# A change to a kernel

A Trainium2 kernel in raw Bass. Each change is traced through the code before it is run; then its result is given, and at the end why.

## The inputs

The reference program's inputs, by name, type and shape:

~~~text
x: float32 [128, 32, 512]
itok_B_0_15: int32 [128]
itok_B_3_7: int32 [128]
itok_B_2_6: int32 [128]
itok_B_0_7: int32 [128]
itok_B_2182_4065: int32 [128]
_lenS: int32 [128]
L0_cond_weights: float32 [16, 32, 32]
L1_cond_A: float32 [8, 512, 16]
L1_cond_B: float32 [8, 16, 512]
L2_cond_W_gate: float32 [1376, 512]
L2_cond_W_up: float32 [1376, 512]
L2_cond_W_down: float32 [512, 1376]
L2_cond_A_gate: float32 [1, 16, 16, 512]
L2_cond_B_gate: float32 [1, 16, 1376, 16]
L2_cond_A_up: float32 [1, 16, 16, 512]
L2_cond_B_up: float32 [1, 16, 1376, 16]
L2_cond_A_down: float32 [1, 16, 16, 1376]
L2_cond_B_down: float32 [1, 16, 512, 16]
L3_cond_W_sess: float32 [8, 32, 64]
L3_cond_b_sess: float32 [8, 64]
L3_cond_W2: float32 [64, 32]
L3_cond_b2: float32 [32]
~~~

## The kernel

This version passes the check below. Parts that the changes do not touch are left out, as marked.

~~~python
BATCH, CH, T = 128, 32, 512
P = 128
NBG = P // CH
G = BATCH // NBG
KH = T // P
F = 1376
FC = -(-F // P)
FLAST = F - (FC - 1) * P
RK = 16
NA1, NA2, NS = 8, 16, 8
HID = 64
BLOCKS = [(0, 512), (512, 512), (1024, F - 1024)]
BROW = 2 * F + T
AGU, AGD = 2 * KH * RK, FC * RK
WGU, WALL = 2 * KH * len(BLOCKS), 2 * KH * len(BLOCKS) + FC
FQ = 16
FP = F // FQ
def build(nc, bass, mybir, x, c0, c1, c2, c3, seqlen, chans, W0, A1, B1, Wg, Wu, Wd, Ag, Bg, Au, Bu,
          Ad, Bd, W3, b3, W2, b2, out):
    from contextlib import ExitStack
    F32, R32, I32, I16 = mybir.dt.float32, mybir.dt.float32r, mybir.dt.int32, mybir.dt.int16
    ALU, ACT = mybir.AluOpType, mybir.ActivationFunctionType
    ctx = ExitStack()
    with ctx:
        ctx.enter_context(nc.allow_non_contiguous_dma(reason="small tables, once"))
        def sb(name, shape, dt):
            return ctx.enter_context(nc.sbuf_tensor(name, shape, dt))
        def sem(name):
            return ctx.enter_context(nc.semaphore(name))
        def f(ap):
            return ap.bitcast(F32)
# ... lines 32 to 54 left out
        ag1r, ag1 = sb("ag1r", [P, NBG, KH * RK], F32), sb("ag1", [P, KH, P], R32)
# ... lines 56 to 70 left out
        SIDE = P // 2
        at_late = nc.sbuf_base
        gh, gl = (sb(n, [P, 2, T], R32) for n in ("gh", "gl"))
        graw = sb("graw", [P, 2, T], F32)
        x1row, x1h, x1l = graw[:, 1, :], gh[:, 1, :], gl[:, 1, :]
        x3raw = sb("x3raw", [P, T], F32)
        agdr, agd = sb("agdr", [P, NBG, AGD], F32), wdh[:, :, T:T + P]
        ath, atl = (sb(n, [P, 2, 512], R32) for n in ("ath", "atl"))
        def at(place):
            here = [place]
            def alloc(name, shape, dt):
                n = 4
                for s in shape[1:]:
                    n *= s
                t = nc.alloc_sbuf_tensor_at(name, shape, dt, offset=here[0])
                here[0] += -(-n // 32) * 32
                return t
            return alloc
# ... lines 89 to 115 left out
        scr_a1 = nc.dram_tensor("scr_a1", [NA1, P, KH * RK], F32, kind="Internal").ap()
        scr_a2 = nc.dram_tensor("scr_a2", [NA2, P, AGU + AGD], F32, kind="Internal").ap()
        scr_b1 = nc.dram_tensor("scr_b1", [NA1, RK, T], F32, kind="Internal").ap()
        scr_b2 = nc.dram_tensor("scr_b2", [NA2, RK, BROW], F32, kind="Internal").ap()
        bank = [ctx.enter_context(nc.psum_tensor(f"bank{i}", [P, 512], F32)) for i in range(8)]
        GATE = [bank[0], bank[2], bank[0]]
        UP = [bank[1], bank[3], bank[1]]
        X, TP, D, M = bank[4], bank[5], bank[6], bank[7]
        HB = [D, TP]
        R, C = bank[2], bank[3]
        HALF = T // 2
        COEF = {"t1": C[:, 0:P], "td": M[:, HALF:HALF + P], "gu": C[:, 0:2 * P]}
        TURNED = {"t1": C[:, P:2 * P], "td": TP[:, 0:P], "gu": C[:, 2 * P:4 * P]}
        d_small, d_tables, d_idx, d_an = sem("d_small"), sem("d_tables"), sem("d_idx"), sem("d_an")
        d_nbg, d_nbu, d_nbd, d_nb1 = (sem(f"d_{n}") for n in ("nbg", "nbu", "nbd", "nb1"))
        d_nwg, d_nwu, d_nwd = sem("d_nwg"), sem("d_nwu"), sem("d_nwd")
        d_scr, d_scr_b2 = sem("d_scr"), sem("d_scr_b2")
        d_x, d_w0, d_ag1, d_bg1, d_agu = (sem(f"d_{n}") for n in ("x", "w0", "ag1", "bg1", "agu"))
        d_bg2, d_agd, d_w3, d_out = (sem(f"d_{n}") for n in ("bg2", "agd", "w3", "out"))
        s_zero, s_iota, s_ident, s_chain, s_const = (sem(f"s_{n}") for n in ("zero", "iota", "ident", "chain", "const"))
        s_tb, s_eb, s_ta, s_ea, s_tw, s_wh, s_wl = (sem(f"s_{n}") for n in ("tb", "eb", "ta", "ea", "tw", "wh", "wl"))
        s_w2h = sem("s_w2h")
        s_pbg, s_pbu, s_pbd, s_pb1 = (sem(f"s_{n}") for n in ("pbg", "pbu", "pbd", "pb1"))
        s_xh, s_xl, s_w0i, s_w0h, s_w0l = (sem(f"s_{n}") for n in ("xh", "xl", "w0i", "w0h", "w0l"))
        s_ag1h, s_ag1l, s_aguh, s_agul, s_agdh, s_agdl = (sem(f"s_{n}") for n in ("ag1h", "ag1l", "aguh", "agul", "agdh", "agdl"))
        s_w3h, s_w3l, s_meta = sem("s_w3h"), sem("s_w3l"), sem("s_meta")
        RING = ["bgd", "gate0", "up0", "gate1", "up1", "gate2", "up2", "bg1"]
        s_rh = {u: sem(f"s_rh_{u}") for u in RING}
        s_rl = {u: sem(f"s_rl_{u}") for u in RING}
        s_l0, s_l1a, s_l1b, s_ga = (sem(f"s_{n}") for n in ("l0", "l1a", "l1b", "ga"))
        s_x1r, s_tx1, s_x2r, s_tx2, s_pre = (sem(f"s_{n}") for n in ("x1r", "tx1", "x2r", "tx2", "pre"))
        s_gate = [sem(f"s_gate{j}") for j in range(3)]
        s_up = [sem(f"s_up{j}") for j in range(3)]
        s_tr = [sem(f"s_tr{j}") for j in range(3)]
        s_dn = [sem(f"s_dn{j}") for j in range(3)]
        s_x3, s_o = sem("s_x3"), sem("s_o")
        s_h = [sem(f"s_h{j}") for j in range(2)]
        s_x1h, s_x1l, s_x2h, s_x2l = (sem(f"s_{n}") for n in ("x1h", "x1l", "x2h", "x2l"))
        s_tm, s_sum, s_tt, s_hh, s_tms, s_ts = ({c: sem(f"s_{n}_{c}") for c in ts}
                                                for n in ("tm", "sum", "tt", "hh", "tms", "ts"))
        s_sil = [sem(f"s_sil{j}") for j in range(3)]
        s_mul = [sem(f"s_mul{j}") for j in range(3)]
        s_ath = [sem(f"s_ath{j}") for j in range(3)]
        s_atl = [sem(f"s_atl{j}") for j in range(3)]
        s_x3r, s_x3h, s_x3l = sem("s_x3r"), sem("s_x3h"), sem("s_x3l")
        s_gelu = [sem(f"s_gelu{j}") for j in range(2)]
        s_gh = [sem(f"s_gh{j}") for j in range(2)]
        s_gl = [sem(f"s_gl{j}") for j in range(2)]
        s_f1, s_f2, s_f3 = sem("s_f1"), sem("s_f2"), sem("s_f3")
        def seen(eng, s, count):
            if not (isinstance(count, int) and count == 0):
                eng.wait_ge(s, count)
        ring_src = {"bg1": (bg1, 0, 512), "bgd": (bg2, 2 * F, 512)}
        for j, (f0, n) in enumerate(BLOCKS):
            ring_src[f"gate{j}"] = (bg2, f0, n)
            ring_src[f"up{j}"] = (bg2, F + f0, n)
        def ring_free(eng, u, g):
            i = RING.index(u)
            if u == "bgd":
                eng.wait_ge(s_up[2], g + 1)
            elif u == "gate0":
                eng.wait_ge(s_l1b, g + 1)
            elif u == "up0":
                seen(eng, s_x3, g)
            elif u == "bg1":
                seen(eng, s_gate[2], g + 1)
            else:
                j = int(u[-1])
                eng.wait_ge((s_gate if u.startswith("gate") else s_up)[j - 1], g + 1)
        def ring_views(u):
            src, o, n = ring_src[u]
            i = RING.index(u) % 2
            return src[:, o:o + n], ringh[:, i, 0:n], ringl[:, i, 0:n]
        def ring_loaded(eng, u, g):
            if u == "bg1":
                eng.wait_ge(d_bg1, 64 * (g + 2))
            else:
                eng.wait_ge(d_bg2, 64 * (g + 1))
        def ring_count(u, g):
            return g + 2 if u == "bg1" else g + 1
        def loop(eng, step):
            step(0, False, True)
            with eng.Fori(0, (G - 2) // 2) as pair:
                step(pair * 2 + 1, True, True)
                step(pair * 2 + 2, True, True)
            step(G - 1, True, False)
        DOWN_UNITS = range(WGU, WGU + 5), range(WGU + 5, WALL)
        def weight_bank(w):
            return bank[w % 8] if w < WGU else bank[(4, 6, 7)[(w - WGU) % 3]]
        def weight_out(w, low):
            src = weight_bank(w)
            if w < WGU:
                t, k, j = w // 12, (w % 12) // 3, w % 3
                f0, n = BLOCKS[j]
                return (wguh, wgul)[low][:, k, t * F + f0:t * F + f0 + n], src[:, 0:n]
            c = w - WGU
            n = P if c < FC - 1 else FLAST
            return (wdh, wdl)[low][0:n, c, 0:T], src[0:n, :]
        def parts(split):
            v = split[:].rearrange("p k (b c r) -> p c k b r", b=NBG, c=2)
            return v[:, 0], v[:, 1]
        def stack_before(eng, c, n, alone=False):
            if c == "t1":
                seen(eng, s_ts["gu"], n)
            elif c == "td":
                eng.wait_ge(s_ts["gu"], n + 1) if alone else eng.wait_ge(s_ts["t1"], n + 2)
            else:
                eng.wait_ge(s_ts["t1"], 1) if alone else eng.wait_ge(s_ts["td"], n)
        x_rows = x.rearrange("b c t -> (b c) t")
        out_rows = out.rearrange("b c t -> (b c) t")
        block = ctx.enter_context(nc.Block())
        @block.sync
        def _(sp):
            for dst, src, done in ((nbg, Bg, d_nbg), (nbu, Bu, d_nbu)):
                v = src[0].rearrange("a (p q) r -> p a (q r)", q=FQ)
                sp.dma_start(dst[0:80], v[0:80]).then_inc(done, 16)
                sp.dma_start(dst[80:FP], v[80:FP]).then_inc(done, 16)
            sp.dma_start(nbd[:], Bd[0].rearrange("a (p q) r -> p a (q r)", q=KH)).then_inc(d_nbd, 16)
            sp.dma_start(nb1[:], A1.rearrange("a (p q) r -> p a (q r)", q=KH)).then_inc(d_nb1, 16)
            sp.dma_start(na1[:], B1.rearrange("a r h -> (a r) h")).then_inc(d_an, 16)
            for dst, src in ((nag, Ag), (nau, Au), (nad, Ad)):
                sp.dma_start(dst[:], src[0].rearrange("(s a) r h -> (a r) s h", s=2)).then_inc(d_an, 16)
            for i, c in enumerate((c0, c1, c2, c3)):
                sp.dma_start(idx[i:i + 1, :], c.rearrange("(o b) -> o b", o=1)).then_inc(d_idx, 16)
            for dst, src, done in ((nwg, Wg, d_nwg), (nwu, Wu, d_nwu)):
                n = (FC - 1) * P
                sp.dma_start(dst[:, 0:FC - 1, :], src[0:n, :].rearrange("(c p) h -> p c h", p=P)).then_inc(done, 16)
                sp.dma_start(dst[0:FLAST, FC - 1, :], src[n:F, :]).then_inc(done, 16)
            sp.wait_ge(d_idx, 64)
            sp.wait_ge(s_zero, 3)
            def chosen(row, n, k):
                return [sp.value_load(idx[row:row + 1, bass.ds(NBG * n + b, 1)], min_val=0, max_val=k - 1)
                        for b in range(NBG)]
            def twice(rows):
                return rows.broadcast_to([2, RK, rows.shape[2]])
            def load_x(n):
                seen(sp, s_xh, n)
                seen(sp, s_xl, n)
                sp.dma_start(xraw[:], x_rows[bass.ds(n * P, P), :]).then_inc(d_x, 16)
            def load_w0(n):
                v = chosen(0, n, 16)
                seen(sp, s_w0i, n)
                for b in range(NBG):
                    q = slice(CH * b, CH * b + CH)
                    sp.dma_start(w0raw[q, q], W0[bass.ds(v[b], 1)].rearrange("a c d -> (a c) d")).then_inc(d_w0, 16)
            def load_rank1(n):
                v = chosen(1, n, NA1)
                seen(sp, s_ag1l, n)
                for b in range(NBG):
                    sp.dma_start(ag1r[:, b, :], scr_a1[bass.ds(v[b], 1)].rearrange("a p n -> (a p) n")).then_inc(d_ag1, 16)
                seen(sp, s_rl["bg1"], n)
                for b in range(NBG):
                    sp.dma_start(bg1[CH * b:CH * b + CH, :], twice(scr_b1[bass.ds(v[b], 1)])).then_inc(d_bg1, 16)
            def load_agu(v, n):
                seen(sp, s_agul, n)
                for b in range(NBG):
                    sp.dma_start(agur[:, b, :], scr_a2[bass.ds(v[b], 1), :, 0:AGU].rearrange("a p n -> (a p) n")).then_inc(d_agu, 16)
            def load_agd(v, n):
                seen(sp, s_agdl, n)
                for b in range(NBG):
                    sp.dma_start(agdr[:, b, :], scr_a2[bass.ds(v[b], 1), :, AGU:AGU + AGD].rearrange("a p n -> (a p) n")).then_inc(d_agd, 16)
            def load_bg2(v, n):
                seen(sp, s_rl["bgd"], n)
                for b in range(NBG):
                    sp.dma_start(bg2[CH * b:CH * b + CH, :], twice(scr_b2[bass.ds(v[b], 1)])).then_inc(d_bg2, 16)
            def load_w3(g):
                v = chosen(3, g, NS)
                seen(sp, s_w3l, g)
                for b in range(NBG):
                    for rows in (CH * b, (CH * b + P // 2) % P):
                        sp.dma_start(w3raw[rows:rows + CH, HID * b:HID * b + HID],
                                     W3[bass.ds(v[b], 1)].rearrange("a c d -> (a c) d")).then_inc(d_w3, 16)
            def store(g, count):
                sp.wait_ge(s_f3, count)
                sp.dma_start(out_rows[bass.ds(g * P, P), :], x3raw[:]).then_inc(d_out, 16)
# ... lines 291 to 296 left out
            sp.dma_start(scr_b1[:], rows1[:]).then_inc(d_scr, 16)
            sp.dma_start(scr_b2[0:8], rows2[:, 0, :]).then_inc(d_scr_b2, 16)
            sp.wait_ge(d_scr, 48)
            sp.wait_ge(s_tw, WGU)
            load_rank1(0)
            sp.dma_start(scr_b2[8:16], rows2[:, 1, :]).then_inc(d_scr_b2, 16)
            v0 = chosen(2, 0, NA2)
            load_agu(v0, 0)
            sp.wait_ge(d_scr_b2, 32)
            load_bg2(v0, 0)
            sp.wait_ge(s_l1a, 1)
            sp.dma_start(nwd[:], Wd.rearrange("(c p) f -> p c f", p=P)).then_inc(d_nwd, 16)
            def step(g, prev, nxt):
                if nxt:
                    load_x(g + 1)
                    load_w0(g + 1)
                    load_rank1(g + 1)
                load_w3(g)
                if nxt:
                    v = chosen(2, g + 1, NA2)
                    load_agu(v, g + 1)
                    if not prev:
                        sp.wait_ge(s_tw, WALL)
                        load_agd(v0, 0)
                    load_agd(v, g + 1)
                if prev:
                    store(g - 1, g)
                if nxt:
                    load_bg2(v, g + 1)
# ... lines 326 to 329 left out
        def _(pool):
# ... lines 331 to 345 left out
            def low(dst, src, high, s):
                nc.gpsimd.tensor_tensor(dst, src, f(high), ALU.subtract).then_inc(s, 1)
            def ring_low(u, g):
                ring_loaded(pool, u, g)
                pool.wait_ge(s_rh[u], ring_count(u, g))
                src, h, l = ring_views(u)
                low(l, src, h, s_rl[u])
            def x_low(n):
                pool.wait_ge(s_xh, n + 1)
                low(xsl[:], xraw[:], xsh[:], s_xl)
            def w0_plus(n):
                pool.wait_ge(d_w0, 64 * (n + 1))
                seen(pool, s_w0l, n)
                nc.gpsimd.tensor_tensor(w0i[:], w0raw[:], ident[:], ALU.add).then_inc(s_w0i, 1)
            def w0_low(n):
                pool.wait_ge(s_w0i, n + 1)
                pool.wait_ge(s_w0h, n + 1)
                low(w0l[:], w0i[:], w0h[:], s_w0l)
            def gathered_low(dst, raw, s_high, s_low, n):
                pool.wait_ge(s_high, n + 1)
                high, lo = parts(dst)
                nc.gpsimd.tensor_tensor(lo, raw[:].rearrange("p b (k r) -> p k b r", r=RK), f(high),
                                        ALU.subtract).then_inc(s_low, 1)
# ... lines 369 to 373 left out
            gathered_low(agu, agur, s_aguh, s_agul, 0)
            def step(g, prev, nxt):
                ring_low("gate0", g)
                ring_low("up0", g)
                ring_low("gate1", g)
                ring_low("up1", g)
                if nxt:
                    w0_plus(g + 1)
                ring_low("gate2", g)
                if nxt:
                    w0_low(g + 1)
                    x_low(g + 1)
                ring_low("up2", g)
                if nxt:
                    gathered_low(ag1, ag1r, s_ag1h, s_ag1l, g + 1)
                gathered_low(agd, agdr, s_agdh, s_agdl, g)
                if nxt:
                    ring_low("bg1", g)
                    gathered_low(agu, agur, s_aguh, s_agul, g + 1)
                ring_low("bgd", g)
            loop(pool, step)
        @block.scalar
        def _(act):
# ... lines 397 to 410 left out
            for u in range(11):
# ... lines 412 to 432 left out
                last.then_inc(s_ea, 1)
            def weights_high(units):
                for w in units:
                    act.wait_ge(s_tw, w + 1)
                    dst, src = weight_out(w, 0)
                    nc.scalar.copy(dst, src).then_inc(s_wh, 1)
            weights_high(range(WGU))
            def copy(dst, src, s):
                nc.scalar.activation(dst, src, ACT.Copy).then_inc(s, 1)
            def ring_high(u, g):
                ring_loaded(act, u, g)
                ring_free(act, u, g)
                src, h, _ = ring_views(u)
                copy(h, src, s_rh[u])
            def x_high(n):
                act.wait_ge(d_x, 16 * (n + 1))
                if isinstance(n, int) and n <= 1:
                    seen(act, s_l0, n)
                else:
                    act.wait_ge(s_h[1], n - 1)
                copy(xsh[:], xraw[:], s_xh)
            def w0_high(n):
                act.wait_ge(s_w0i, n + 1)
                seen(act, s_l0, n)
                copy(w0h[:], w0i[:], s_w0h)
            def gathered_high(dst, raw, d, used, s, n):
                act.wait_ge(d, 64 * (n + 1))
                seen(act, used, n)
                copy(parts(dst)[0], raw[:].rearrange("p b (k r) -> p k b r", r=RK), s)
            def stack_high(c, k, alone=False):
                act.wait_ge(s_tt[c], k + 1)
                stack_before(act, c, k, alone)
                n = ts[c].shape[1]
                copy(hh[:, 0:n], TURNED[c], s_hh[c])
            def x1_high(n):
                act.wait_ge(s_tx1, n + 1)
                copy(x1h, X[:], s_x1h)
            def x2_high(n):
                act.wait_ge(s_tx2, n + 1)
                copy(x2h[:], X[:], s_x2h)
            x_high(0)
            w0_high(0)
            x1_high(0)
            gathered_high(ag1, ag1r, d_ag1, s_l1a, s_ag1h, 0)
            ring_loaded(act, "bg1", -1)
            first_bg1, first_slot, _ = ring_views("bg1")
            copy(first_slot, first_bg1, s_rh["bg1"])
            stack_high("t1", 0)
            gathered_high(agu, agur, d_agu, s_ga, s_aguh, 0)
            x2_high(0)
            def silu(j, g):
                act.wait_ge(s_gate[j], g + 1)
                if j:
                    act.wait_ge(s_tr[j - 1], g + 1)
                else:
                    seen(act, s_tr[2], g)
                n = BLOCKS[j][1]
                nc.scalar.activation(sil[:, 0:n], GATE[j][:, 0:n], ACT.Silu).then_inc(s_sil[j], 1)
            def act_high(j, g):
                act.wait_ge(s_tr[j], g + 1)
                if j == 2:
                    act.wait_ge(s_dn[0], g + 1)
                else:
                    seen(act, s_dn[2 if j == 0 else 1], g)
                nf = -(-BLOCKS[j][1] // P) * P
                if j == 2:
                    nc.scalar.activation(ath[:, 0, 0:2 * P], TP[:, 0:2 * P], ACT.Copy)
                    copy(ath[0:FLAST, 0, 2 * P:3 * P], TP[0:FLAST, 2 * P:3 * P], s_ath[j])
                else:
                    copy(ath[:, j, 0:nf], TP[:, 0:nf], s_ath[j])
            def gelu(half, g):
                act.wait_ge(s_h[half], g + 1)
                seen(act, s_f3, g)
                nc.scalar.activation(graw[:, half, :], HB[half][:], ACT.Gelu,
                                     bias=cols[:, 3 + half:4 + half]).then_inc(s_gelu[half], 1)
            def gelu_high(half, g):
                act.wait_ge(s_gelu[half], g + 1)
                seen(act, s_o, g)
                copy(gh[:, half, :], graw[:, half, :], s_gh[half])
            def last_layer_a(g):
                gelu(0, g)
                gelu(1, g)
                gelu_high(0, g)
                gelu_high(1, g)
            def last_layer_b(g):
                act.wait_ge(s_o, g + 1)
                act.wait_ge(s_gl[0], g + 1)
                nc.scalar.activation(graw[:, 0, :], M[:], ACT.Identity, bias=b2col[:, 0:1]).then_inc(s_f1, 1)
            def w3_high(g):
                act.wait_ge(d_w3, 128 * (g + 1))
                act.wait_ge(s_meta, g + 1)
                seen(act, s_h[1], g)
                for half in range(2):
                    o = slice(half * P, half * P + P)
                    last = nc.scalar.activation(w3h[:, o], w3raw[:, o], ACT.Copy, scale=cols[:, half:half + 1])
                last.then_inc(s_w3h, 1)
            def x3_high(g, last):
                act.wait_ge(s_x3r, g + 1)
                act.wait_ge(s_l0, g + 1 if last else g + 2)
                nc.scalar.activation(x3s[0][0:SIDE], x3raw[0:SIDE, :], ACT.Copy)
                copy(x3s[1][SIDE:P], x3raw[SIDE:P, :], s_x3h)
            def step(g, prev, nxt):
                ring_high("gate0", g)
                stack_high("gu", g, not prev)
                ring_high("up0", g)
                if prev:
                    x3_high(g - 1, False)
                silu(0, g)
                ring_high("gate1", g)
                ring_high("up1", g)
                if prev:
                    last_layer_a(g - 1)
                ring_high("gate2", g)
                if nxt:
                    w0_high(g + 1)
                    x_high(g + 1)
                if not prev:
                    act.wait_ge(d_scr_b2, 32)
                    weights_high(DOWN_UNITS[0])
                if prev:
                    nc.scalar.activation(scrap[:], colf[:, 0:1], ACT.Silu)
                silu(1, g)
                if not prev:
                    weights_high(DOWN_UNITS[1])
                ring_high("up2", g)
                if nxt:
                    gathered_high(ag1, ag1r, d_ag1, s_l1a, s_ag1h, g + 1)
                act_high(0, g)
                if prev:
                    last_layer_b(g - 1)
                gathered_high(agd, agdr, d_agd, s_dn[2], s_agdh, g)
                silu(2, g)
                if nxt:
                    ring_high("bg1", g)
                    gathered_high(agu, agur, d_agu, s_ga, s_aguh, g + 1)
                act_high(1, g)
                if nxt:
                    x1_high(g + 1)
                ring_high("bgd", g)
                if nxt:
                    stack_high("t1", g + 1)
                act_high(2, g)
                if nxt:
                    x2_high(g + 1)
                w3_high(g)
                stack_high("td", g, not nxt)
            loop(act, step)
            nc.scalar.activation(scrap[:], colf[:, 0:1], ACT.Gelu)
            x3_high(G - 1, True)
            last_layer_a(G - 1)
            last_layer_b(G - 1)
        @block.vector
        def _(dve):
            chain = [0]
            def link(ins):
                chain[0] += 1
                ins.then_inc(s_chain, 1)
                dve.wait_ge(s_chain, chain[0])
            link(nc.vector.memset(tab2[FLAST:P, :, AGU + AGD - RK:AGU + AGD], 0.0))
            link(nc.vector.memset(mask[:], 0.0))
            for b in range(NBG):
                q = slice(CH * b, CH * b + CH)
                link(nc.vector.memset(mask[q, q], 1.0))
            dve.wait_ge(s_iota, 2)
            dve.wait_ge(s_ident, 2)
            link(nc.vector.tensor_scalar(pidx[:, 1:2], pidx[:, 0:1], CH - 1, None, ALU.bitwise_and))
            link(nc.vector.tensor_scalar(pidx[:, 2:3], pidx[:, 0:1], 4, 1, ALU.logical_shift_right, ALU.bitwise_and))
            link(nc.vector.tensor_copy(colf[:, 0:2], pidx[:, 1:3]))
            link(nc.vector.tensor_scalar(colf[:, 2:3], colf[:, 1:2], -2.0, 1.0, ALU.mult, ALU.add))
            dve.wait_ge(d_nbg, 32)
            nc.vector.tensor_copy(pbg[:].rearrange("p q a r -> p a q r"), nbg[:].rearrange("p a (q r) -> p a q r", r=RK)).then_inc(s_pbg, 1)
            def rank_rows(u):
                dve.wait_ge(s_tb, u + 1)
                src = bank[u % 4]
                if u < 16:
                    t, s, q = u // 8, (u // 4) % 2, u % 4
                    dst = rows2[:, s, t * F:(t + 1) * F].rearrange("p (m q i) -> p q i m", q=4, i=4)[:, q]
                    last = nc.vector.tensor_copy(dst, src[:, 0:4 * FP].rearrange("p (i m) -> p i m", i=4))
                elif u < 18:
                    dst = rows2[:, u - 16, 2 * F:BROW].rearrange("p (m i) -> p i m", i=KH)
                    last = nc.vector.tensor_copy(dst, src[:].rearrange("p (i m) -> p i m", i=KH))
                else:
                    last = nc.vector.tensor_copy(rows1[:].rearrange("p (m i) -> p i m", i=KH),
                                                 src[:].rearrange("p (i m) -> p i m", i=KH))
                last.then_inc(s_eb, 1)
            for u in range(8):
                rank_rows(u)
            dve.wait_ge(d_tables, 16 * 5)
            for b in range(NBG):
                q = slice(CH * b, CH * b + CH)
                for half in range(2):
                    link(nc.vector.tensor_scalar(meta[q, :, half], bcc[q, :].rearrange("p (g b) -> p b g", b=NBG)[:, 2 * half + b % 2],
                                                 colf[q, 0:1], None, ALU.is_gt))
                link(nc.vector.tensor_copy(meta[q, :, 2], bcs[q, :].rearrange("p (g b) -> p b g", b=NBG)[:, b]))
            for half in range(2):
                q = slice(HID * half, HID * half + HID)
                link(nc.vector.tensor_copy(pair[q], bci[q, :].rearrange("p (g s b) -> p g s b", s=2, b=2)[:, :, :, half]))
            for a in range(NS):
                dst = btmp[:] if a else meta[:, :, 3:5]
# ... lines 632 to 638 left out
            link(nc.vector.tensor_tensor(w2l[:], w2raw[:], f(w2h[:]), ALU.subtract))
            def weights_low(units):
                for w in units:
                    dve.wait_ge(s_wh, w + 1)
                    dst, src = weight_out(w, 1)
                    high, _ = weight_out(w, 0)
                    nc.vector.tensor_tensor(dst, src, f(high), ALU.subtract).then_inc(s_wl, 1)
            weights_low(range(WGU))
            def low(dst, src, high, s):
                nc.vector.tensor_tensor(dst, src, f(high), ALU.subtract).then_inc(s, 1)
# ... lines 649 to 663 left out
            def stack(c, k, alone=False):
                dve.wait_ge(s_hh[c], k + 1)
                stack_before(dve, c, k, alone)
                n = ts[c].shape[1]
                nc.vector.tensor_scalar(tms[:, 0:n], TURNED[c], colf[:, 1:2], None, ALU.mult).then_inc(s_tms[c], 1)
                dve.wait_ge(s_tms[c], k + 1)
                nc.vector.scalar_tensor_tensor(out=ts[c][:], in0=f(hh[:, 0:n]), scalar=colf[:, 2:3], in1=tms[:, 0:n],
                                               op0=ALU.mult, op1=ALU.add).then_inc(s_ts[c], 1)
            def add_t1(n):
                add_parts("t1", 1.0, n, s_l1a, "gu", n, "td", max(n - 1, 0) if isinstance(n, int) else n - 1)
            def stack_t1(n):
                if not (isinstance(n, int) and n < 2):
                    dve.wait_ge(s_x3, n - 1)
                stack("t1", n)
            def add_td(g, last):
                if last:
                    add_parts("td", 0.5, g, s_dn[2], "gu", g + 1, "td", g)
                else:
                    add_parts("td", 0.5, g, s_dn[2], "t1", g + 2, "t1", g + 2)
            def stack_td(g, last):
                dve.wait_ge(s_l1b, g + 1 if last else g + 2)
                stack("td", g, last)
            def add_gu(n, first):
                add_parts("gu", 0.5, n, s_ga, "t1" if first else "td", 1 if first else n, "gu", n)
            def stack_gu(n, first):
                seen(dve, s_up[2], n)
                stack("gu", n, first)
            def x1_row(n):
                dve.wait_ge(s_l0, n + 1)
                if not (isinstance(n, int) and n < 2):
                    dve.wait_ge(s_f3, n - 1)
                nc.vector.tensor_copy(x1row, R[:]).then_inc(s_x1r, 1)
            def x1_low(n):
                dve.wait_ge(s_x1h, n + 1)
                low(x1l, X[:], x1h, s_x1l)
            def x2_row(n):
                dve.wait_ge(s_l1b, n + 1)
                seen(dve, s_pre, n)
                nc.vector.tensor_copy(x2row[:], R[:]).then_inc(s_x2r, 1)
            def x2_low(n):
                dve.wait_ge(s_x2h, n + 1)
                low(x2l[:], X[:], x2h[:], s_x2l)
            def keep_x2(g):
                seen(dve, d_out, g * 16)
                nc.vector.tensor_copy(x3raw[:], x2row[:]).then_inc(s_pre, 1)
            x1_row(0)
            x1_low(0)
            add_t1(0)
            stack_t1(0)
            x2_row(0)
            x2_low(0)
            add_gu(0, True)
            def mul(j, g):
                dve.wait_ge(s_sil[j], g + 1)
                dve.wait_ge(s_up[j], g + 1)
                n = BLOCKS[j][1]
                nc.vector.tensor_tensor(sil[:, 0:n], UP[j][:, 0:n], sil[:, 0:n], ALU.mult).then_inc(s_mul[j], 1)
            def act_low(j, g):
                dve.wait_ge(s_ath[j], g + 1)
                if j == 2:
                    nc.vector.tensor_tensor(atl[:, 0, 0:2 * P], TP[:, 0:2 * P], f(ath[:, 0, 0:2 * P]), ALU.subtract)
                    low(atl[0:FLAST, 0, 2 * P:3 * P], TP[0:FLAST, 2 * P:3 * P], ath[0:FLAST, 0, 2 * P:3 * P], s_atl[j])
                else:
                    low(atl[:, j, :], TP[:], ath[:, j, :], s_atl[j])
            def gelu_low(g):
                for half in range(2):
                    dve.wait_ge(s_gh[half], g + 1)
                    low(gl[:, half, :], graw[:, half, :], gh[:, half, :], s_gl[half])
            def finish(g):
                dve.wait_ge(s_f1, g + 1)
                nc.vector.scalar_tensor_tensor(out=graw[:, 1, :], in0=iota_t[:], scalar=cols[:, 2:3], in1=graw[:, 0, :],
                                               op0=ALU.is_lt, op1=ALU.mult).then_inc(s_f2, 1)
                dve.wait_ge(s_f2, g + 1)
                nc.vector.tensor_tensor(x3raw[:], x3raw[:], graw[:, 1, :], ALU.add).then_inc(s_f3, 1)
            def next_cols(g):
                if isinstance(g, int) and g == 0:
                    dve.wait_ge(s_const, 1)
                nc.vector.tensor_copy(cols[:], meta[:, bass.ds(g, 1), :].rearrange("p g c -> p (g c)")).then_inc(s_meta, 1)
            def x3_row(g):
                dve.wait_ge(s_x3, g + 1)
                dve.wait_ge(s_pre, g + 1)
                nc.vector.tensor_tensor(x3raw[:, 0:HALF], D[:, 0:HALF], x3raw[:, 0:HALF], ALU.add)
                nc.vector.tensor_tensor(x3raw[:, HALF:T], M[:, 0:HALF], x3raw[:, HALF:T], ALU.add).then_inc(s_x3r, 1)
                dve.wait_ge(s_x3h, g + 1)
                nc.vector.tensor_tensor(x3s[0][SIDE:P], x3raw[0:SIDE, :], f(x3s[0][0:SIDE]), ALU.subtract)
                low(x3s[1][0:SIDE], x3raw[SIDE:P, :], x3s[1][SIDE:P], s_x3l)
            def step(g, prev, nxt):
                stack_gu(g, not prev)
                if prev:
                    x3_row(g - 1)
                mul(0, g)
                if prev:
                    gelu_low(g - 1)
                else:
                    weights_low(DOWN_UNITS[0])
                mul(1, g)
                if not prev:
                    weights_low(DOWN_UNITS[1])
                act_low(0, g)
                if prev:
                    finish(g - 1)
                next_cols(g)
                if nxt:
                    x1_row(g + 1)
                mul(2, g)
                act_low(1, g)
                if nxt:
                    x1_low(g + 1)
                if nxt:
                    add_t1(g + 1)
                    stack_t1(g + 1)
                act_low(2, g)
                keep_x2(g)
                if nxt:
                    x2_row(g + 1)
                    x2_low(g + 1)
                dve.wait_ge(s_w3h, g + 1)
                for half in range(2):
                    o = slice(half * P, half * P + P)
                    last = nc.vector.scalar_tensor_tensor(out=w3l[:, o], in0=w3raw[:, o], scalar=cols[:, half:half + 1],
                                                          in1=f(w3h[:, o]), op0=ALU.mult, op1=ALU.subtract)
                last.then_inc(s_w3l, 1)
                add_td(g, not nxt)
                if nxt:
                    add_gu(g + 1, False)
                stack_td(g, not nxt)
            loop(dve, step)
            x3_row(G - 1)
            gelu_low(G - 1)
            finish(G - 1)
        @block.tensor
        def _(pe):
            pe.wait_ge(s_ident, 2)
            def tr(dst, src, n):
                return nc.tensor.transpose(dst, src, ident[0:n, 0:n])
            def b_unit(u):
                for first, ready in ((0, s_pbg), (8, s_pbu), (16, s_pbd), (18, s_pb1)):
                    if u == first:
                        pe.wait_ge(ready, 1)
                if u >= 4:
                    pe.wait_ge(s_eb, u - 3)
                dst = bank[u % 4]
                for i in range(4):
                    if u < 16:
                        t, s, q = u // 8, (u // 4) % 2, u % 4
                        src = (pbg, pbu)[t][:, 4 * q + i, 8 * s:8 * s + 8, :].rearrange("p a r -> p (a r)")
                        last = tr(dst[:, i * FP:(i + 1) * FP], src, FP)
                    else:
                        src = pbd[:, i, 8 * (u - 16):8 * (u - 16) + 8, :] if u < 18 else pb1[:, i]
                        last = tr(dst[:, i * P:(i + 1) * P], src.rearrange("p a r -> p (a r)"), P)
                last.then_inc(s_tb, 1)
            def a_unit(u):
                if u == 0:
                    pe.wait_ge(d_an, 64)
                if u >= 4:
                    pe.wait_ge(s_ea, u - 3)
                dst = bank[4 + u % 4]
                if u == 0:
                    pieces = [(na1[:, k * P:(k + 1) * P], P) for k in range(KH)]
                elif u < 5:
                    which, s = (u - 1) // 2, (u - 1) % 2
                    pieces = [((nag, nau)[which][:, s, k * P:(k + 1) * P], P) for k in range(KH)]
                else:
                    s, j = (u - 5) // 3, (u - 5) % 3
                    pieces = [(nad[:, s, c * P:min(F, (c + 1) * P)], min(P, F - c * P)) for c in range(4 * j, min(FC, 4 * j + 4))]
                for i, (src, m) in enumerate(pieces):
                    last = tr(dst[0:m, i * P:(i + 1) * P], src, P)
                last.then_inc(s_ta, 1)
            for u in range(19):
                b_unit(u)
                if u >= 8:
                    a_unit(u - 8)
            pe.wait_ge(s_ea, 11)
            pe.wait_ge(s_eb, 19)
            def weight_units(units, busy):
                for w in units:
                    if w - busy >= (0 if w < WGU else WGU):
                        pe.wait_ge(s_wl, w - busy + 1)
                    dst = weight_bank(w)
                    if w < WGU:
                        t, k, j = w // 12, (w % 12) // 3, w % 3
                        for c in range(4 * j, min(FC, 4 * j + 4)):
                            m = min(P, F - c * P)
                            o = (c - 4 * j) * P
                            last = tr(dst[:, o:o + m], (nwg, nwu)[t][0:m, c, k * P:(k + 1) * P], m)
                    else:
                        c = w - WGU
                        m = min(P, F - c * P)
                        for k in range(KH):
                            last = tr(dst[0:m, k * P:(k + 1) * P], nwd[:, k, c * P:c * P + m], P)
                    last.then_inc(s_tw, 1)
            pe.wait_ge(d_nwg, 32)
            weight_units(range(WGU // 2), 8)
            pe.wait_ge(d_nwu, 32)
            pe.wait_ge(s_wl, WGU // 2)
            weight_units(range(WGU // 2, WGU), 8)
            pe.wait_ge(s_wl, WGU)
            def passes(dst, sh, sl, mh, ml, first, last_):
                nc.tensor.matmul(dst, sh, mh, start=first, stop=False)
                nc.tensor.matmul(dst, sl, mh, start=False, stop=False)
                return nc.tensor.matmul(dst, sh, ml, start=False, stop=last_)
            def turn(c, k):
                pe.wait_ge(s_sum[c], k + 1)
                for i in range(ts[c].shape[1] // P):
                    last = tr(TURNED[c][:, i * P:(i + 1) * P], tsum[c][:, i * P:(i + 1) * P], P)
                last.then_inc(s_tt[c], 1)
            def chunk(ap, k):
                return ap[:, k * P:(k + 1) * P]
            def layer0(n):
                pe.wait_ge(s_xl, n + 1)
                pe.wait_ge(s_w0l, n + 1)
                seen(pe, s_mul[1], n)
                passes(R[:], w0h[:], w0l[:], xsh[:], xsl[:], True, True).then_inc(s_l0, 1)
            def turn_x(src, ready, done, n):
                pe.wait_ge(ready, n + 1)
                for k in range(KH):
                    last = tr(chunk(X, k), chunk(src, k), P)
                last.then_inc(done, 1)
            def turn_x1(n):
                seen(pe, s_x2l, n)
                turn_x(x1row, s_x1r, s_tx1, n)
            def turn_x2(n):
                turn_x(x2row, s_x2r, s_tx2, n)
            def layer1_a(n):
                pe.wait_ge(s_x1l, n + 1)
                pe.wait_ge(s_ag1l, n + 1)
                for k in range(KH):
                    nc.tensor.matmul(COEF["t1"], chunk(x1h, k), ag1[:, k, :], start=(k == 0), stop=False)
                    last = nc.tensor.matmul(COEF["t1"], chunk(x1l, k), ag1[:, k, :], start=False, stop=(k == KH - 1))
                last.then_inc(s_l1a, 1)
            def rank_b(dst, stat, u, n, o=0, check=True):
                i = RING.index(u) % 2
                nc.tensor.matmul(dst, stat, ringh[:, i, o:o + n], start=False, stop=False, skip_group_check=not check)
                return nc.tensor.matmul(dst, stat, ringl[:, i, o:o + n], start=False, stop=True, skip_group_check=not check)
            def layer1_b(n):
                pe.wait_ge(s_ts["t1"], n + 1)
                pe.wait_ge(s_rl["bg1"], n + 1)
                rank_b(R[:], ts_x[:], "bg1", T, check=False).then_inc(s_l1b, 1)
            def rank_gu_a(n):
                pe.wait_ge(s_x2l, n + 1)
                pe.wait_ge(s_agul, n + 1)
                for k in range(KH):
                    both = agu[:].rearrange("p (w k) n -> p k w n", w=2)[:, k]
                    nc.tensor.matmul(COEF["gu"], chunk(x2h, k), both, start=(k == 0), stop=False)
                    last = nc.tensor.matmul(COEF["gu"], chunk(x2l, k), both, start=False, stop=(k == KH - 1))
                last.then_inc(s_ga, 1)
            def dense(which, j, chunks=range(KH)):
                f0, n = BLOCKS[j]
                dst, o = (GATE, UP)[which][j], which * F + f0
                for k in chunks:
                    passes(dst[:, 0:n], chunk(x2h, k), chunk(x2l, k), wguh[:, k, o:o + n], wgul[:, k, o:o + n],
                           k == 0, False)
            def rank_gu_b(which, j, g):
                n = BLOCKS[j][1]
                pe.wait_ge(s_ts["gu"], g + 1)
                u = ("gate", "up")[which] + str(j)
                pe.wait_ge(s_rl[u], g + 1)
                rank_b((GATE, UP)[which][j][:, 0:n], ts_gu[:, which * P:(which + 1) * P], u, n) \
                    .then_inc((s_gate, s_up)[which][j], 1)
            def transpose_act(j, g):
                pe.wait_ge(s_mul[j], g + 1)
                if j:
                    pe.wait_ge(s_atl[j - 1], g + 1)
                else:
                    seen(pe, s_gelu[1], g)
                for i in range(-(-BLOCKS[j][1] // P)):
                    m = min(P, BLOCKS[j][1] - i * P)
                    last = tr(TP[0:m, i * P:(i + 1) * P], sil[:, i * P:i * P + m], P)
                last.then_inc(s_tr[j], 1)
            def down(c, g):
                j, i = c // 4, c % 4
                if c == 0:
                    pe.wait_ge(s_agdl, g + 1)
                    seen(pe, s_gelu[0], g)
                    seen(pe, s_f1, g)
                if i == 0:
                    pe.wait_ge(s_atl[j], g + 1)
                m = min(P, F - c * P)
                h, l = (a[0:m, j % 2, i * P:(i + 1) * P] for a in (ath, atl))
                end = c == FC - 1
                first = c == 0
                if end:
                    nc.tensor.matmul(M[:, 0:HALF], h, wdl[0:m, c, HALF:T], start=False, stop=False, skip_group_check=True)
                nc.tensor.matmul(D[:, 0:HALF], h, wdh[0:m, c, 0:HALF], start=first, stop=False)
                nc.tensor.matmul(M[:, 0:HALF + P], h, wdh[0:m, c, HALF:T + P], start=first, stop=False)
                nc.tensor.matmul(D[:, 0:HALF], h, wdl[0:m, c, 0:HALF], start=False, stop=False)
                if not end:
                    nc.tensor.matmul(M[:, 0:HALF], h, wdl[0:m, c, HALF:T], start=False, stop=False)
                nc.tensor.matmul(D[:, 0:HALF], l, wdh[0:m, c, 0:HALF], start=False, stop=end)
                last = nc.tensor.matmul(M[:, 0:HALF + P], l, wdh[0:m, c, HALF:T + P], start=False, stop=end)
                if i == 3 or end:
                    last.then_inc(s_dn[j], 1)
            def rank_down_b(g):
                pe.wait_ge(s_ts["td"], g + 1)
                pe.wait_ge(s_rl["bgd"], g + 1)
                rank_b(D[:, 0:HALF], ts_x[:], "bgd", HALF, 0, check=False)
                rank_b(M[:, 0:HALF], ts_x[:], "bgd", HALF, HALF, check=False).then_inc(s_x3, 1)
            def layer3_a(g):
                pe.wait_ge(s_x3l, g + 1)
                pe.wait_ge(s_w3l, g + 1)
                for half in range(2):
                    nc.tensor.matmul(HB[half][:], chunk(w3h, half), x3s[half][:], start=True, stop=False)
                    nc.tensor.matmul(HB[half][:], chunk(w3l, half), x3s[half][:], start=False, stop=True).then_inc(s_h[half], 1)
            def layer3_b(g):
                for half in range(2):
                    pe.wait_ge(s_gl[half], g + 1)
                    o = HID * (1 - half)
                    last = passes(M[:], w2h[:, o:o + P], w2l[:, o:o + P], gh[:, half, :], gl[:, half, :], half == 0, half == 1)
                last.then_inc(s_o, 1)
            layer0(0)
            turn_x1(0)
            layer1_a(0)
            turn("t1", 0)
            layer1_b(0)
            turn_x2(0)
            rank_gu_a(0)
            def step(g, prev, nxt):
                seen(pe, s_mul[2], g)
                dense(0, 0)
                turn("gu", g)
                if prev:
                    rank_down_b(g - 1)
                dense(1, 0)
                rank_gu_b(0, 0, g)
                rank_gu_b(1, 0, g)
                dense(0, 1, range(0, 2))
                if prev:
                    layer3_a(g - 1)
                dense(0, 1, range(2, KH))
                rank_gu_b(0, 1, g)
                if not prev:
                    pe.wait_ge(d_nwd, 16)
                    weight_units(DOWN_UNITS[0], 3)
                dense(1, 1)
                rank_gu_b(1, 1, g)
                transpose_act(0, g)
                if prev:
                    layer3_b(g - 1)
                else:
                    weight_units(DOWN_UNITS[1], 3)
                pe.wait_ge(s_mul[0], g + 1)
                dense(0, 2)
                if not prev:
                    pe.wait_ge(s_wl, WALL)
                rank_gu_b(0, 2, g)
                if nxt:
                    layer0(g + 1)
                transpose_act(1, g)
                dense(1, 2)
                rank_gu_b(1, 2, g)
                if nxt:
                    turn_x1(g + 1)
                for c in range(FC):
                    down(c, g)
                    if c == 2 and nxt:
                        layer1_a(g + 1)
                    if c == 3 and nxt:
                        turn("t1", g + 1)
                    if c == 3:
                        transpose_act(2, g)
                    if c == 5 and nxt:
                        layer1_b(g + 1)
                    if c == 7 and nxt:
                        turn_x2(g + 1)
                if nxt:
                    rank_gu_a(g + 1)
                turn("td", g)
            loop(pe, step)
            rank_down_b(G - 1)
            layer3_a(G - 1)
            layer3_b(G - 1)
_INS = ["x", "itok_B_0_15", "itok_B_3_7", "itok_B_2_6", "itok_B_0_7", "itok_B_2182_4065", "_lenS",
        "L0_cond_weights", "L1_cond_A", "L1_cond_B", "L2_cond_W_gate", "L2_cond_W_up", "L2_cond_W_down",
        "L2_cond_A_gate", "L2_cond_B_gate", "L2_cond_A_up", "L2_cond_B_up", "L2_cond_A_down",
        "L2_cond_B_down", "L3_cond_W_sess", "L3_cond_b_sess", "L3_cond_W2", "L3_cond_b2"]
def kernel(**inputs):
    import numpy as _np
    import concourse.bass as _bass
    import concourse.bacc as _bacc
    from concourse import mybir as _mybir
    from concourse.bass_utils import run_bass_kernel_spmd as _run
    nc = _bacc.Bacc("TRN2", target_bir_lowering=False, num_devices=1, dynamic_dma_scratch_size=1024)
    arrays, args = {}, []
    for name in _INS:
        a = _np.ascontiguousarray(inputs[name])
        arrays[f"in_{name}_dram"] = a
        args.append(nc.dram_tensor(f"in_{name}_dram", a.shape, _mybir.dt.from_np(a.dtype), kind="ExternalInput").ap())
    out = nc.dram_tensor("out_0_dram", (BATCH, CH, T), _mybir.dt.float32, kind="ExternalOutput").ap()
    build(nc, _bass, _mybir, *args, out)
    r = _run(nc, [arrays], core_ids=[0])
    return r.results[0]["out_0_dram"]
~~~

## The check

Each version is built for the chip and then run in the instruction-level simulator with its race detector on. The run must end, and the outputs must be finite and agree with the reference within bounds. A version can fail by a data race, a semaphore race, a deadlock, NaN or inf, wrong values, a read of memory that it has not written, or a refusal by the build. The simulator fills memory that was never written with NaN and refuses most reads of bytes that still belong to an earlier tile.

## Change 1, to the kernel above

~~~diff
--- before.py
+++ after.py
@@ -199,7 +199,7 @@
                 step(pair * 2 + 1, True, True)
                 step(pair * 2 + 2, True, True)
             step(G - 1, True, False)
-        DOWN_UNITS = range(WGU, WGU + 5), range(WGU + 5, WALL)
+        DOWN_UNITS = [range(w, min(w + 3, WALL)) for w in range(WGU, WALL, 3)]
         def weight_bank(w):
             return bank[w % 8] if w < WGU else bank[(4, 6, 7)[(w - WGU) % 3]]
         def weight_out(w, low):
@@ -543,25 +543,31 @@
                 if prev:
                     last_layer_a(g - 1)
                 ring_high("gate2", g)
-                if nxt:
-                    w0_high(g + 1)
-                    x_high(g + 1)
                 if not prev:
                     act.wait_ge(d_scr_b2, 32)
                     weights_high(DOWN_UNITS[0])
+                    weights_high(DOWN_UNITS[1])
+                if nxt:
+                    w0_high(g + 1)
+                    x_high(g + 1)
                 if prev:
                     nc.scalar.activation(scrap[:], colf[:, 0:1], ACT.Silu)
+                else:
+                    weights_high(DOWN_UNITS[2])
                 silu(1, g)
+                ring_high("up2", g)
+                if nxt:
+                    gathered_high(ag1, ag1r, d_ag1, s_l1a, s_ag1h, g + 1)
                 if not prev:
-                    weights_high(DOWN_UNITS[1])
-                ring_high("up2", g)
-                if nxt:
-                    gathered_high(ag1, ag1r, d_ag1, s_l1a, s_ag1h, g + 1)
+                    weights_high(DOWN_UNITS[3])
                 act_high(0, g)
                 if prev:
                     last_layer_b(g - 1)
-                gathered_high(agd, agdr, d_agd, s_dn[2], s_agdh, g)
-                silu(2, g)
+                    gathered_high(agd, agdr, d_agd, s_dn[2], s_agdh, g)
+                    silu(2, g)
+                else:
+                    silu(2, g)
+                    gathered_high(agd, agdr, d_agd, s_dn[2], s_agdh, g)
                 if nxt:
                     ring_high("bg1", g)
                     gathered_high(agu, agur, d_agu, s_ga, s_aguh, g + 1)
@@ -755,10 +761,11 @@
                 if prev:
                     gelu_low(g - 1)
                 else:
-                    weights_low(DOWN_UNITS[0])
+                    for lot in DOWN_UNITS[0:3]:
+                        weights_low(lot)
                 mul(1, g)
                 if not prev:
-                    weights_low(DOWN_UNITS[1])
+                    weights_low(DOWN_UNITS[3])
                 act_low(0, g)
                 if prev:
                     finish(g - 1)
@@ -994,23 +1001,28 @@
                 if not prev:
                     pe.wait_ge(d_nwd, 16)
                     weight_units(DOWN_UNITS[0], 3)
-                dense(1, 1)
+                dense(1, 1, range(0, 2))
+                if not prev:
+                    weight_units(DOWN_UNITS[1], 3)
+                dense(1, 1, range(2, KH))
                 rank_gu_b(1, 1, g)
+                if not prev:
+                    weight_units(DOWN_UNITS[2], 3)
                 transpose_act(0, g)
                 if prev:
                     layer3_b(g - 1)
                 else:
-                    weight_units(DOWN_UNITS[1], 3)
+                    weight_units(DOWN_UNITS[3], 3)
                 pe.wait_ge(s_mul[0], g + 1)
                 dense(0, 2)
-                if not prev:
-                    pe.wait_ge(s_wl, WALL)
                 rank_gu_b(0, 2, g)
                 if nxt:
                     layer0(g + 1)
                 transpose_act(1, g)
                 dense(1, 2)
                 rank_gu_b(1, 2, g)
+                if not prev:
+                    pe.wait_ge(s_wl, WALL)
                 if nxt:
                     turn_x1(g + 1)
                 for c in range(FC):
~~~

### Trace

1. Hunks in order.
- `DOWN_UNITS`: FC = 11, WGU = 24 and WALL = 35, so the two ranges become four: 24–26, 27–29, 30–32, 33–34.
- Scalar step: in the first step, lots 0 and 1 are copied before `w0_high`/`x_high`, lot 2 before `silu(1)`, and lot 3 after `ring_high("up2")` and the `ag1` copy. In the first step `silu(2)` also moves ahead of `gathered_high(agd...)`. This touches `s_tw`, `s_wh`, `wdh`, `sil`, `agd`.
- Vector step: lots 0–2 come before `mul(1)`, lot 3 after it. This touches `s_wl`, `wdl`.
- Tensor step: `dense(1, 1)` is split into k 0–1 and k 2–3. Units are issued in four places, and `s_wl >= WALL` moves from before `rank_gu_b(0, 2)` to before `turn_x1`. Banks 4, 6, 7.

2. Are the units covered once each? `range(w, min(w + 3, WALL))` for w = 24, 27, 30, 33 ends with range(33, 35). All four lots are issued once on Tensor, Scalar and Vector, in ascending order on each. `s_tw`, `s_wh` and `s_wl` therefore rise from 24 to 35 with matching counts.

3. Which banks do the units write, and who still reads them? The banks are 24→4, 25→6, 26→7, 27→4, 28→6, 29→7, 30→4, 31→6, 32→7, 33→4, 34→6. For w ≥ 27, `pe.wait_ge(s_wl, w - busy + 1)` asks 25 at w = 27, 28 at w = 30, 31 at w = 33 and 32 at w = 34. Each value means that the unit three earlier was subtracted by Vector, which had itself waited for Scalar's copy through `s_wh`. Both readers of the bank are finished. For 24–26, bank 4 held X until `s_x2l`, which `rank_gu_a(0)` awaited; banks 6 and 7 have had no printed reader pending since setup.

4. Does interleaving transposes disturb `dense(1, 1)`? Its accumulation is in UP[1] = bank 3, opened at k = 0 and continued at k = 2 with `start` false. The Trainium skill's PSUM page says that clearing covers the output's 2 KiB bank only. Lot 1 writes 4, 6 and 7, so bank 3 keeps its bits. Bank 3 was also C for the "gu" coefficients; `rank_gu_b(0, 0, g)` waited `s_ts["gu"]` earlier, which closes that reuse.

5. First-trip deadlock question, up to lot 2.
- Tensor finishes `rank_gu_b(0, 1, 0)`, then issues 24–26. Scalar's preceding `ring_high("gate2")` needs `s_gate[1] >= 1`, already raised there.
- Scalar copies 24–26. Vector has passed `mul(0)`, since `silu(0)` and `s_up[0]` precede, and subtracts them.
- Tensor's unit 27 gets `s_wl` 25, 28 gets 26, 29 gets 27. Scalar's lot 1 needs `s_tw` 28 to 30, with nothing between that waits on a later Scalar instruction.
- `rank_gu_b(1, 1, 0)` needs `s_rl["up1"]`; Pool does that before `w0_plus(1)`, and `s_rh["up1"]` came from Scalar before the lots.
- Scalar then waits `s_w0i >= 2`: SP's `load_x(1)` and `load_w0(1)` need only counts of 1 already reached, and Pool's `w0_plus(1)` follows `up1`. `x_high(1)` asks `s_l0 >= 1`, met.
- Units 30–32 need `s_wl` 28–30, supplied by lot 1; Scalar's lot 2 follows.

No cycle appears so far.

6. Lot 3 and `silu(1)`. `silu(1)` needs `s_tr[0]`; Tensor reaches `transpose_act(0)` after issuing 32, whose bank wait is `s_wl` 30 and whose `s_mul[0]` is set. Units 33 and 34 need 31 and 32, within Vector's third lot and ahead of `mul(1)`. Meanwhile Scalar runs `ring_high("up2")` on `s_up[1] >= 1`, raised before lot 2 on Tensor, and the `ag1` copy on `d_ag1` 128 and `s_l1a` 1. SP's `load_rank1(1)` is ahead of SP's `s_tw >= WALL`, so that copy does not depend on lot 3. Scalar then reaches `s_tw` 34 and 35, and Vector's lot 3 after `mul(1)` receives `s_wh` 34 and 35.

7. Is the moved `s_wl >= WALL` too late? Between the old and new places Tensor writes bank 0 (`dense(0, 2)`, after `s_mul[0]`), bank 2 (`layer0(1)`, after `s_mul[1] >= 1`), bank 5 (`transpose_act(1)`, after `s_atl[0]`) and bank 1 (`dense(1, 2)`). None is 4, 6 or 7. `turn_x1(1)` writes X = bank 4 and `down` writes D = 6 and M = 7, both after the wait. `down` is also Tensor's first reader of the `wdh`/`wdl` weights. The wait still precedes every such use.

8. Could anything overwrite `nwd` before its last transpose? Its placement is left out; the SP wait on `s_l1a` and the name `at_late` make an overlay on `gh`, `graw`, `ath`, `atl` or `agdr` conceivable. Checking those writers in the first step:
- `act_high(0)` writes `ath` after Scalar's lot 3 waited `s_tw` 35.
- `act_low(0)` writes `atl` after lot 3 on Vector.
- `x1_row(1)` writes `graw` later still on Vector, ordered through `s_wh` 35.
- SP's `load_agd(v0, 0)` follows `sp.wait_ge(s_tw, WALL)`.

Every printed writer is ordered behind the transposes even under that overlay. The first write to `wdh` is still behind `act.wait_ge(d_scr_b2, 32)`; Vector's `wdl` follows through `s_wh`.

9. `silu(2)` ahead of the `agd` copy. It needs `s_gate[2]` and `s_tr[1]`. Tensor supplies these after `s_rl["gate2"]`, `s_xl` 2, `s_w0l` 2, `s_mul[1]` and `s_atl[0]`. Pool makes its items before its own `gathered_low(agd...)`: gate2, `w0_low`, `x_low`. Vector's `act_low(0)` depends on `act_high(0)`, which is before `silu(2)`. So no item needs `agd`. The write to `sil` is after the transpose of block 1 read it, by `s_tr[1]`. The `agd` copy then waits `d_agd` 64, SP having passed `s_tw` 35. `down(0)` still waits `s_agdl >= 1`.

10. Tail of the first step. Tensor meets `s_wl` 35, then `turn_x1(1)` on `s_x1r` 2, from `x1_row(1)` after `s_l0` 2. Scalar's `ring_high("bg1")` has `s_gate[2]`, the `agu` copy has `s_ga` 1, and `act_high(1)` has `s_tr[1]`; then `x1_high(1)`. Vector's `mul(2)` precedes `x1_low(1)` and needs `silu(2)` and `s_up[2]`, both before Tensor's new wait or independent of it. `add_parts` is left out and is not altered.

11. Middle trip, such as g = 7, and last trip g = G − 1 = 31. With `prev` true, no lot runs. Scalar keeps `w0_high`, `x_high`, the scrap Silu, `silu(1)`, `up2`, `ag1`, `act_high(0)`, `last_layer_b`, `agd`, `silu(2)`: the former sequence. `dense(1, 1, 0..1)` followed directly by 2..3 is the former instruction stream. `nxt` false only drops its former guarded pieces.

12. Weighing. No fault follows from the printed lines. The riskiest new access is the overwriting of banks 4, 6 and 7 with the barrier moved later; `pe.wait_ge(s_wl, WALL)` just before `turn_x1(g + 1)` closes it, with lot 3's `s_tw` wait guarding `ath`. The forecast is that the version should pass, the remaining doubt lying in the left-out placement.

Verdict before the run: it passes the check (chance of passing: 90 in 100).

### Result

The version passed the check.

## Why change 1 passed

A near version failed with a data race:

~~~text
RaceCondition: Single-core race (core 0)
WRITE(graw) without proper synchronization with prior op READ(nwd_71) which is PE instruction #357, but this WRITE is only synchronized with PE instructions through #351.
Prior Instruction I-3174 :  PE Matmult out=[dt.float32@bank4_set+128:[[512, 128], [1, 128]]] in=[dt.float32@ident_set:[[128, 128], [1, 128]], dt.float32@nwd_71_set+2528:[[5504, 128], [1, 128]]] start_tensor_calc=True stop_tensor_calc=True is_transpose=True tile_size=(128, 128) tile_position=(0, 0) 
Current Instruction I-2408 : DVE TensorCopy wait:S[s_l0]>=2 out=[dt.float32@graw_set+512:[[1024, 128], [1, 512]]] in=[dt.float32@bank2_set:[[512, 128], [1, 512]]]  update:S[s_x1r]++1
~~~

From that version to this one (the hunks that bear on the fault; 3 others are left out):

~~~diff
--- before.py
+++ after.py
@@ -761,10 +762,10 @@
                     gelu_low(g - 1)
                 else:
-                    weights_low(DOWN_UNITS[0])
-                    weights_low(DOWN_UNITS[1])
+                    for lot in DOWN_UNITS[0:3]:
+                        weights_low(lot)
                 mul(1, g)
+                if not prev:
+                    weights_low(DOWN_UNITS[3])
                 act_low(0, g)
-                if not prev:
-                    weights_low(DOWN_UNITS[2])
                 if prev:
                     finish(g - 1)
@@ -772,6 +773,4 @@
                 if nxt:
                     x1_row(g + 1)
-                if not prev:
-                    weights_low(DOWN_UNITS[3])
                 mul(2, g)
                 act_low(1, g)
@@ -1003,21 +1002,22 @@
                     pe.wait_ge(d_nwd, 16)
                     weight_units(DOWN_UNITS[0], 3)
-                dense(1, 1)
+                dense(1, 1, range(0, 2))
+                if not prev:
+                    weight_units(DOWN_UNITS[1], 3)
+                dense(1, 1, range(2, KH))
                 rank_gu_b(1, 1, g)
                 if not prev:
-                    weight_units(DOWN_UNITS[1], 3)
+                    weight_units(DOWN_UNITS[2], 3)
                 transpose_act(0, g)
                 if prev:
                     layer3_b(g - 1)
+                else:
+                    weight_units(DOWN_UNITS[3], 3)
                 pe.wait_ge(s_mul[0], g + 1)
                 dense(0, 2)
                 rank_gu_b(0, 2, g)
-                if not prev:
-                    weight_units(DOWN_UNITS[2], 3)
                 if nxt:
                     layer0(g + 1)
                 transpose_act(1, g)
-                if not prev:
-                    weight_units(DOWN_UNITS[3], 3)
                 dense(1, 2)
                 rank_gu_b(1, 2, g)
~~~

The placement of `nwd` is left out, but the message shows its bytes under `graw`. So every transpose that reads those bytes of `nwd` must finish before `x1_row(1)` writes `x1row`, which is `graw[:, 1, :]`.

The near version broke this. Element 2528 of `nwd_71` is 1376 + 9 × 128, so k = 1 and c = 9: unit 33, which goes to bank 4 at column 128, as the message prints. There Tensor issued lot 3 after `layer0(g + 1)` and `transpose_act(1, g)`, and Vector ran `weights_low(DOWN_UNITS[3])` after `x1_row`. The copy waited only for `s_l0` >= 2. The numbering fits: #351 is likely the end of `layer0`, four transposes follow, then unit 33's k = 0 and k = 1, which is #357.

Here lot 3 stands before `dense(0, 2)`, hence before `layer0(1)`. The Trainium skill's TensorE page says matmuls complete in program order, so `s_l0` = 2 covers it. Vector's `weights_low(DOWN_UNITS[3])`, before `act_low(0)`, also waits `s_wh` 35, which follows `s_tw` 35. The deciding rule, that a write must be synchronized with the earlier read, is from the message; the waits are code.

On a chip. No chip run of this version is shown, and a pass in the simulator leaves that open.

The trace in hindsight. The forecast was right. Step 8 decided it: it suspected `nwd` under `graw` and ordered `x1_row(1)` "through `s_wh` 35". It did not use the second path, `s_l0` = 2 after lot 3 on Tensor. Step 7 has one false detail: `dense(0, 2)` stands before both the old and the new place of the `s_wl` wait, so the bank 0 write between them is `rank_gu_b(0, 2, g)`; its conclusion holds, since bank 0 is none of 4, 6 and 7. Step 8 rested on a guess about left-out placement; the near version's message confirms the overlay with `graw` only, and `gh`, `ath`, `atl` and `agdr` stay unconfirmed. Step 12 ranked banks 4, 6 and 7 as the riskiest access, whereas the near run shows `graw` to be the place that breaks. The pass settles, for the simulator, the deadlock questions of steps 5, 6, 9 and 10 and the late `s_wl` wait of step 7. Step 10 left `add_parts` unseen but unaltered.

To carry over. When transposes that read a staging buffer are moved later or split into lots, check for each new owner of its bytes that the first write waits on something after the last lot, since a semaphore raised by an earlier Tensor instruction covers nothing issued behind it.
